# A change to a kernel

A Trainium2 kernel in raw Bass. Each change is traced through the code before it is run; then its result is given, and at the end why.

## The inputs

From the reference program:

~~~python
kernel_name = 'mk_hybrid_d1_jaxref_r8_c4e386'
~~~

The reference program's inputs, by name, type and shape:

~~~text
L0_attn_a_x: float32 [8, 512, 128]
L0_attn_a_W: float32 [400, 128]
L0_attn_b_Wq: float32 [128, 128]
L0_attn_b_Wk: float32 [128, 128]
L0_attn_b_Wv: float32 [128, 128]
L0_attn_b_Wgamma: float32 [128, 16]
L0_attn_b_Wf: float32 [128, 16]
L0_attn_b_Wg1: float32 [128, 8]
L0_attn_b_Wg2: float32 [8, 128]
L0_attn_b_Wo: float32 [128, 128]
L0_attn_b_norm_w: float32 [128]
L0_ffn_w_red: float32 [128, 16]
L0_ffn_wg: float32 [8, 16]
L0_ffn_w1: float32 [8, 128, 512]
L0_ffn_b1: float32 [8, 512]
L0_ffn_w2: float32 [8, 512, 128]
L0_ffn_b2: float32 [8, 128]
~~~

## The kernel

This version passes the check below. Parts that the changes do not touch are left out, as marked.

~~~python
from contextlib import ExitStack
import concourse.bass as bass
from concourse import mybir
F32 = mybir.dt.float32
BF16 = mybir.dt.bfloat16
I32 = mybir.dt.int32
ALU = mybir.AluOpType
ACT = mybir.ActivationFunctionType
AX = mybir.AxisListType
RMAX = bass.bass_isa.ReduceOp.max
P = 128
B, T, C = 8, 512, 128
H, HD = 16, 8
# ... lines 14 to 43 left out
CH = 8
NCH = T // CH
EPS_K = 1e-12
def attention(nc, x, xin, W, fs, keep, w_red, wg, b1, b2):
    with ExitStack() as ctx:
        def sb(name, shape, dt=F32):
            return ctx.enter_context(nc.sbuf_tensor("a_" + name, shape, dt))
# ... lines 51 to 56 left out
        wn = sb("wn", [P, 4, C])
# ... lines 58 to 134 left out
        TURN, QK, VALUES, SUMS, DECAY = 4, 6, 9, 15, 22
# ... lines 136 to 141 left out
        def _(sp):
# ... lines 143 to 145 left out
            def features(bb, k):
                for c, done in enumerate(("split_hi", "split_mid", "split_lo")):
                    sp.wait_ge(s[done], 2 * bb + 2)
                    for t, at in enumerate((Q_AT, K_AT)):
                        sp.dma_start(scratch[k, t, :, at[c], :],
                                     parts[:, t, c, :].unsqueeze(1).broadcast_to([P, len(range(NPARTS)[at[c]]), T]))\
# ... lines 152 to 187 left out
        def _(pool):
            st = 0
            def step(ins):
                nonlocal st
                st += 1
                ins.then_inc(s["c_step"], 1)
                pool.wait_ge(s["c_step"], st)
# ... lines 195 to 198 left out
            pool.wait_ge(s["c_step"], st)
# ... lines 200 to 206 left out
            pool.wait_ge(s["c_step"], st)
# ... lines 208 to 213 left out
            pool.wait_ge(s["c_step"], st)
# ... lines 215 to 225 left out
            pool.wait_ge(s["c_step"], st)
            pool.sem_inc(s["consts"], 1)
            def values_off(bb, k, j, first=False):
# ... lines 229 to 236 left out
                pool.tensor_tensor(
                    vo[:, vo_at(j, j + 1):vo_at(j, j + 1) + n, :, :],
                    vd[:, k, j, :, :].unsqueeze(1).broadcast_to([P, n, NP, 18]),
                    reach[:, :, j, j:NM - 1].rearrange("p a i -> p i a").unsqueeze(3)
                    .broadcast_to([P, n, NP, 18]), ALU.mult).then_inc(s["vo_done"], 1)
# ... lines 242 to 263 left out
            def add_half(b, k, hf):
                step = 5 * (2 * b + hf)
                pool.wait_ge(s["fin_step"], step + 3)
                pool.tensor_tensor(y[:, :, :, :], acc[:, :, :, 0:HD],
                                   rnorm[:, :, :].unsqueeze(3).broadcast_to([P, 16, 2, HD]), ALU.mult)\
# ... lines 269 to 354 left out
        def _(act):
            act.dma_start(wn[:, 0:3, :], W[0:3 * C, :].rearrange("(j p) c -> p j c", p=P)).then_inc(s["w_in"], 16)
            act.dma_start(wn[0:H, 3, :], W[3 * C:3 * C + H, :]).then_inc(s["w_in"], 16)
            act.wait_ge(s["w_in"], 32)
            act.activation(sq[:, :], wn[:, 0, :], ACT.Square, accum_out=wss[:, 0:1]).then_inc(s["guard_step"], 1)
            act.activation(dia_sb[:, 0, 0:C], wn[:, 1, :], ACT.Square, accum_out=wss[:, 1:2]).then_inc(s["guard_step"], 1)
# ... lines 361 to 364 left out
            def turned(bb):
                act.wait_ge(s["xnT_ps"], bb + 1)
                act.wait_ge(s["v_ps"], bb)
                act.activation(xnT[:, :], M0[:, :], ACT.Copy).then_inc(s["xnT_sb"], 1)
            def split_high(bb, t):
                act.wait_ge(s["qk_ps"], 2 * bb + t + 1)
                act.wait_ge(s["parts_out"], 96 * bb)
                act.activation(parts[:, t, 0, :], (M0, M1)[t][:, :], ACT.Copy).then_inc(s["split_hi"], 1)
            def split_mid(bb, t):
                act.wait_ge(s["split_rest"], 2 * bb + t + 1)
                act.activation(parts[:, t, 1, :], rest[:, t, :], ACT.Copy).then_inc(s["split_mid"], 1)
            def values(bb, k, q, first=False):
# ... lines 377 to 382 left out
                for par in range(2):
                    lo, hi = L * par, L * par + L
                    act.activation(
                        vd[lo:hi, k, 4 * q:4 * q + 4, :, 9 * par:9 * par + HD],
                        (M0, M1)[q][lo:hi, 0:288].rearrange("p (m c) -> p m c", c=72)[:, :, 0:64]
                        .rearrange("p m (a d) -> p m a d", d=HD), ACT.Copy).then_inc(s["v_sb"], 1)
# ... lines 389 to 417 left out
            def off_copy(b, hf):
# ... lines 419 to 421 left out
                act.activation(off_sb[:, hf, :], pOff[:, :], ACT.Copy).then_inc(s["off_done"], 1)
# ... lines 423 to 462 left out
            act.activation(here[:, 1:NM, :], here[:, 0:1, :].broadcast_to([KC, NM - 1, P]), ACT.Copy)\
                .then_inc(s["consts"], 1)
            act.activation(there[:, :, 1:NM, :], there[:, :, 0:1, :].broadcast_to([KC, NP, NM - 1, L]), ACT.Copy)\
# ... lines 466 to 483 left out
        def _(dve):
# ... lines 485 to 535 left out
            dve.tensor_scalar(wn[:, 0, :], wn[:, 0, :], guard[:, 1:2], None, ALU.mult).then_inc(s["w_scaled"], 1)
            def normalize(bb, first=False):
# ... lines 538 to 540 left out
                for i in range(TT):
                    j = TT * bb + i
                    dve.tensor_scalar(xn[:, i, :], x[:, bass.ds(j, 1), :].rearrange("p a c -> p (a c)"),
                                       mv[:, bass.ds(j, 1), 0:1].rearrange("p a c -> p (a c)"),
                                       rstd[:, 0, bass.ds(j, 1)], ALU.subtract, ALU.mult).then_inc(s["xn_done"], 1)
# ... lines 546 to 588 left out
            def reach_sums(bb):
# ... lines 590 to 594 left out
                dve.tensor_tensor(reach[:, :, :, :], b_cum[:, :, :].unsqueeze(2).broadcast_to([P, NP, NM, NM]),
                                  tail[:, :, :].unsqueeze(3).broadcast_to([P, NP, NM, NM]), ALU.add)\
# ... lines 597 to 617 left out
            def finish(b, k, hf, part):
# ... lines 619 to 627 left out
                if part == 0:
                    et = e_tok[:, k, :].rearrange("p (a x) -> p a x", x=4)[:, :, 2 * hf:2 * hf + 2].unsqueeze(3)\
                        .broadcast_to([P, 16, 2, 9])
# ... lines 631 to 635 left out
                if part == 3:
                    dve.tensor_tensor(y[:, :, :, :], acc[:, :, :, 0:HD],
                                      rnorm[:, :, :].unsqueeze(3).broadcast_to([P, 16, 2, HD]), ALU.mult)\
                        .then_inc(s["fin_step"], 1)
                if part == 4:
                    xs = x[:, bass.ds(TT * b, TT), :].rearrange("p i (a c) -> p (i a) c", c=32)[:, :, 16 * hf:16 * hf + 16]
# ... lines 642 to 716 left out
        def _(pe):
# ... lines 718 to 724 left out
            for j in range(3):
                pe.transpose(M0[:, P * j:P * j + P], wn[:, j, :], ident[:, :])
            pe.transpose(M0[:, 384:400], wn[0:H, 3, :], ident[0:H, 0:H]).then_inc(s["guard_step"], 1)
# ... lines 728 to 766 left out
            def decay_sums(bb, m):
# ... lines 768 to 780 left out
                pe.matmul(M[:, :].rearrange("p (a t) -> p a t", t=L), ident_b[:, :],
                          never[:, :].unsqueeze(1).broadcast_to([P, NP, L]), start=False, stop=True)\
                    .then_inc(s["decay_ps"], 1)
            def scores(b, k, n):
# ... lines 785 to 790 left out
                for Q in range(4):
                    p = 2 * Q + hf
                    at = L * (end - first) * (Q % 2)
                    for par in range(2):
                        lo, hi = L * par, L * par + L
                        ins = pe.matmul(pS[lo:hi, 2 * (n % 2) + Q // 2, at:at + L * (end - first)],
# ... lines 797 to 799 left out
            def attend(b, k, n):
# ... lines 801 to 813 left out
                for i in range(first, end):
                    for Q in range(4):
                        p = 2 * Q + hf
                        lo, hi = 32 * Q, 32 * Q + 18
                        wi = w[:, Q, L * (i - first):L * (i - first) + L]
# ... lines 819 to 889 left out
def experts(nc, x, xs_dram, ys_dram, s, keep, f, w_red, wg, w1, b1, w2, b2, out):
    with ExitStack() as ctx:
        def sb(name, shape, dt=F32):
            return ctx.enter_context(nc.sbuf_tensor(f"f{f}_" + name, shape, dt))
# ... lines 894 to 908 left out
        before = keep["before"]
# ... lines 910 to 970 left out
        def _(sp):
# ... lines 972 to 978 left out
            def ffn(f):
                sp.wait_ge(s["til_step"], 9 * f + 1)
                for e in range(E):
                    end = sp.value_load(fill[0:1, e:e + 1], min_val=0, max_val=(E - 1) * AREA + B * T)
                    sp.dma_start(xs_dram[f][bass.ds(end, ST), :].rearrange("(p a) c -> p (a c)", p=P),
# ... lines 984 to 987 left out
                def load(r, q):
                    j = SLOTS * r + q
                    g = NS * f + j
                    row = sp.value_load(rows[0:1, bass.ds(j, 1)], min_val=0, max_val=SPARE_ROW)
# ... lines 992 to 997 left out
                    sp.dma_start(xs[:, q, :, :], xs_dram[f][bass.ds(row, ST), :]
# ... lines 999 to 1001 left out
                    sp.dma_start(w1s[:, q, :], w1[bass.ds(e, 1), :, :].rearrange("e p f -> p (e f)"))\
# ... lines 1003 to 1005 left out
                    sp.dma_start(w2s[:, q, :, :], w2[bass.ds(e, 1), :, :].rearrange("e (k p) d -> p (e k) d", p=P))\
                        .then_inc(ws_in[q], 16)
                    sp.dma_start(bias[:, q, :], biasT[:, bass.ds(e, 1), :].rearrange("p e k -> p (e k)")).then_inc(ws_in[q], 16)
# ... lines 1009 to 1029 left out
        def _(pool):
            def ffn(f):
# ... lines 1032 to 1034 left out
                for i in range(NT):
# ... lines 1036 to 1038 left out
                    pool.indirect_dma_start(xs_dram[f][:, :], bass.IndirectOffsetOnAxis(ap=pos[:, i:i + 1], axis=0),
                                            xa[:, i, :], None).then_inc(s["scat_done"], 16)
                def give_back(r, q):
                    pool.wait_ge(s["o_sb"], NS * f + SLOTS * r + q + 1)
                    pool.sem_inc(s["give"], 1)
                    for a in range(NC2):
                        pool.indirect_dma_start(ys_dram[f][:, :], bass.IndirectOffsetOnAxis(ap=who[:, q, a:a + 1], axis=0),
# ... lines 1046 to 1053 left out
        def _(act):
# ... lines 1055 to 1057 left out
            def ffn(f):
                act.wait_ge(s["f_consts"], 1)
                act.activation(grid(oh, 0)[:, :, 0], area_at[:, :], ACT.Copy).then_inc(s["carry"], 1)
# ... lines 1061 to 1064 left out
                def turned(g):
# ... lines 1066 to 1069 left out
                    act.activation(rT[:, g % 2, :], (bA, bB)[g % 2][:, :], ACT.Copy).then_inc(s["rT_sb"], 1)
                def carry(g):
# ... lines 1072 to 1075 left out
                    act.activation(grid(oh, g + 1)[:, :, 0], grid(cinc, g)[:, :, tiles_of(g)], ACT.Copy).then_inc(s["carry"], 1)
# ... lines 1077 to 1087 left out
                def x_copy(r, q, late=True):
# ... lines 1089 to 1092 left out
                    act.activation(xsT[:, q % 2, :], bA[:, 0:ST], ACT.Copy).then_inc(s["x_sb"], 1)
# ... lines 1094 to 1116 left out
        def _(dve):
# ... lines 1118 to 1166 left out
            def choose(g):
# ... lines 1168 to 1170 left out
                tb = top[:, at].unsqueeze(2).broadcast_to([P, n, E])
# ... lines 1172 to 1177 left out
                dve.tensor_tensor(hit[:, at, :], hit[:, at, :], pref[:, :].unsqueeze(1).broadcast_to([P, n, E]),
# ... lines 1179 to 1184 left out
                dve.tensor_tensor(grid(oh, g)[:, :, 1:], pref[:, :].unsqueeze(2).broadcast_to([P, E, n]),
                                  first[:, at].unsqueeze(1).broadcast_to([P, E, n]), ALU.is_equal)\
# ... lines 1187 to 1205 left out
            def tiles():
# ... lines 1207 to 1216 left out
                step(dve.tensor_tensor(more[:, :, :], total.unsqueeze(2).broadcast_to([P, E, nk]), k_at[:, :, :],
# ... lines 1218 to 1221 left out
                step(dve.tensor_tensor(past[:, :, :], tile_at[:, :].unsqueeze(2).broadcast_to([P, NS, E]),
                                       ends[:, :].unsqueeze(1).broadcast_to([P, NS, E]), ALU.is_ge))
                step(dve.tensor_tensor(past_r[:, :, :], past[:, :, :],
                                       rest_e[:, :].unsqueeze(1).broadcast_to([P, NS, E]), ALU.mult))
# ... lines 1226 to 1401 left out
def delta_rule(nc, x, row_in, counted, Wq, Wk, Wv, Wgamma, Wf, Wg1, Wg2, Wo, norm_w):
    with ExitStack() as ctx:
        def sb(name, shape, dt=F32):
            return ctx.enter_context(nc.sbuf_tensor("d_" + name, shape, dt))
# ... lines 1406 to 1413 left out
        for n in """cc_step c_consts stat_done rstd_step rstd_ready cw_in cn_done
            p_ps p_sb kp_done kd_ps gp_ps fg_in v_in knorm_sq knorm_step
            fg_sig decay_step prod_done sums_done qk_red w_step kpp_sb chain fetched act_step po_mul sum_ps o_red o_last
            gate_sig wo_step ot_ps oy_ps ost_step o_rstd o_sqrt ost_done""".split():
            s[n] = sem("d_" + n)
        (k_in, k_in_0), (q_in, q_in_0), (cs_ps, cs_ps_0) = counted
        og_done = [sem(f"og_done{k}") for k in range(2)]
        cq_out, cf_out = ([sem(f"{n}{k}") for k in range(2)] for n in ("cq_out", "cf_out"))
        o_out = [(cq_out[k], 8 * B) for k in range(2)] + [(cf_out[k], 16 * B) for k in range(2)]
        ident = sb("ident", [P, P])
        ones = sb("ones", [P, P])
        stats = sb("stats", [P, NT, 6])
        mv = sb("mv", [P, NT, 2])
        rstd = sb("rstd", [P, 4, NT])
        wqkv = sb("wqkv", [P, 3, C])
        wfg = sb("wfg", [P, 2 * H + HD])
        wg2 = sb("wg2", [2 * H + HD, C])
        wo = sb("wo", [P, C])
        nw = sb("nw", [P, 1])
        wo_c = sb("wo_c", [P, C])
        og = sb("og", [P, 3, T])
        eps_ln = sb("eps_ln", [P, 1])
        gate = sb("gate", [P, B, T])
        Q = sb("Q", [P, HD, CH, NCH])
        K = sb("K", [P, HD, CH, NCH])
        W = sb("W", [P, HD, CH, NCH])
        V = sb("V", [P, HD, CH, NCH])
        fg = sb("fg", [P, 2, T])
        alpha = sb("alpha", [P, T])
        beta = sb("beta", [P, T])
        G = sb("G", [P, CH, CH + 1, NCH])
        LL = sb("LL", [P, CH, CH, NCH])
        QQ = sb("QQ", [P, CH, CH, NCH])
        pb_d = sb("pb_d", [P, CH * HD * NCH])
        pb_p = sb("pb_p", [P, CH * HD * NCH])
        cn = pb_d[:, 0:2 * T].rearrange("p (k i c) -> p k i c", k=2, c=C)
        act3 = (og, pb_d[:, 2 * T:5 * T].rearrange("p (i t) -> p i t", t=T))
        cT = (pb_p[:, 0:T], pb_p[:, T:2 * T])
        fgl = (pb_p[0:2 * H, 2 * T:3 * T], pb_p[0:2 * H, 3 * T:4 * T])
        O = LL[:, :, :, :].rearrange("p j i c -> p (j i c)").rearrange("p (d t) -> p d t", t=T)
        og_flat = og[:, :, :].rearrange("p i t -> p (i t)")
        n_pu = HD * CH * (HD + 1)
        pu = og_flat[:, 0:2 * n_pu].rearrange("p (a v j k) -> p a v j k", a=2, v=HD, j=CH)
        ahead = og_flat[:, 2 * n_pu:2 * n_pu + 4 * CH * HD].rearrange("p (a i x) -> p a i x", a=2, i=2)
        g_flat = G[:, :, :, :].rearrange("p j i c -> p (j i c)")
        ob_a = g_flat[:, n_pu:n_pu + B * T // 2].rearrange("p (b t) -> p b t", b=B)
        ob_b = g_flat[:, n_pu + B * T // 2:n_pu + 3 * B * T // 4].rearrange("p (b t) -> p b t", b=B)
# ... lines 1461 to 1466 stand in the diff
        omv = sb("omv", [P, NT, 2])
        ors = sb("ors", [P, 2, NT])
        c0 = psum("c0", [P, T])
        c1 = psum("c1", [P, T])
        c2 = psum("c2", [P, T])
        c3 = psum("c3", [P, T])
        c4 = psum("c4", [P, T])
        c5 = psum("c5", [P, T])
        c6 = psum("c6", [P, T])
        c7 = psum("c7", [P, T])
        S = [t[:, 0:HD * HD].rearrange("p (v k) -> p v k", k=HD) for t in (c0, c1)]
        X = [t[:, 0:HD * CH].rearrange("p (v j) -> p v j", j=CH) for t in (c2, c3)]
        block = ctx.enter_context(nc.Block())
        def item(kind, b):
            at = 5 * b + 1 + ("q", "T", "k", "v", "f").index(kind)
            if kind == "T":
                return at - 5 if b else 0
            return at - 1 if b == B - 1 and kind != "q" else at
        def bank(kind, b):
            return (c0, c1, c2)[item(kind, b) % 3]
        N_ITEMS = item("f", B - 1) + 1
        pick = LL[:, :, :, :].rearrange("p j i c -> p (j i c)")[:, 0:2 * P - H]
        kd_in = [G[:, :, :, :].rearrange("p j i c -> p (j i c)")[:, 2304 * k:2304 * k + 2304] for k in range(2)]
        kd_sum = ((c3[:, :], 0), (c4[:, :], 512), (c6[:, :], 1024), (c7[:, 0:256], 1536), (c5[:, :], 1792))
        rn_of = W[:, :, :, :].rearrange("p d j c -> p (d j c)")
        N_KK = 5
        QK = [(j, lo, min(4, j + 1 - lo)) for j in range(CH) for lo in range(0, j + 1, 4)]
        banks = (c0, c1, c2, c3, c4, c5, c6, c7)
        def slot(k):
            return (c0, c1, c2, c5, c6, c7)[k // 2][:, 256 * (k % 2):256 * (k % 2) + 256]
        def qk_total(k, n):
            return slot(k)[:, 0:NCH * n].rearrange("p (i c) -> p i c", c=NCH)
        KW = [(i, lo, min(4, CH - lo)) for i in range(CH - 1) for lo in range(i, CH, 4)]
        PIECES = [("qk",) + p for p in QK] + [("kw",) + p for p in KW]
        KW_AT = len(QK)
        def held(g, n):
            return (pb_d, pb_p)[g // 2 % 2][:, 2048 * (g % 2):2048 * (g % 2) + 512 * n]
        def kw_total(i):
            return banks[3 + i % 2]
        UNITS = [(0, 0), (1, 0), (0, 1), (1, 1), (2, 0), (2, 1), (3, 0), (3, 1)]
# ... lines 1507 to 1515 left out
        def _(sp):
# ... lines 1517 to 1530 left out
            def relayout():
                for b in range(B):
# ... lines 1533 to 1540 left out
                    if b == 5:
                        to_heads(0, Q, 0, 4, q_in)
# ... lines 1543 to 1549 left out
                to_heads(0, Q, 4, 8, q_in)
                to_heads(2, V, 0, 4, s["v_in"])
                to_heads(2, V, 4, 8, s["v_in"])
            def back():
                o_rows = o_dram.rearrange("b (h d) t -> (b h) d t", d=HD)
                for k, (lo, hi, groups) in enumerate(((0, T // 2, 8), (T // 2, 3 * T // 4, 12), (3 * T // 4, T, 16))):
                    sp.wait_ge(s["o_red"], groups)
                    if k == 2:
                        sp.wait_ge(s["o_last"], 2)
                    sp.dma_start(o_rows[:, :, lo:hi], O[:, :, lo:hi]).then_inc(o_out[k][0], 16)
                    sp.wait_ge(o_out[k][0], o_out[k][1] + 16)
                    if k == 0:
                        for q in range(4):
                            sp.dma_start(ob_a[:, 2 * q:2 * q + 2, :],
                                         o_dram[2 * q:2 * q + 2, :, lo:hi].rearrange("b p t -> p b t"))\
                                .then_inc(row_in[q], 16)
                    else:
                        for h in range(2):
                            sp.dma_start((ob_b, ob_c)[k - 1][:, 4 * h:4 * h + 4, :],
                                         o_dram[4 * h:4 * h + 4, :, lo:hi].rearrange("b p t -> p b t"))\
                                .then_inc(row_in[2 * k + 2 + h], 16)
            relayout()
            back()
        @block.gpsimd
        def _(pool):
            st = 0
            def step(ins):
                nonlocal st
                st += 1
                ins.then_inc(s["cc_step"], 1)
                pool.wait_ge(s["cc_step"], st)
            step(pool.memset(ident[:, :], 0.0))
            step(pool.memset(ones[:, :], 1.0 / C))
            step(pool.memset(eps_ln[:, :], EPS_LN))
            step(pool.memset(pick[:, :], 0.0))
            step(pool.memset(pick[:, P - H:P], 1.0))
            step(pool.affine_select(out=pick[:, P - H:P], in_=pick[:, P - H:P], compare_op=ALU.is_ge, fill=0.0,
                                    base=0, pattern=[[-HD, H]], channel_multiplier=1))
            step(pool.affine_select(out=pick[:, P - H:P], in_=pick[:, P - H:P], compare_op=ALU.is_ge, fill=0.0,
                                    base=HD - 1, pattern=[[HD, H]], channel_multiplier=-1))
            step(pool.memset(QQ[:, :, :, :].rearrange("p j i c -> p (j i c)"), 0.0))
            pool.affine_select(out=ident[:, :], in_=ident[:, :], compare_op=ALU.not_equal, fill=1.0,
                               base=0, pattern=[[-1, P]], channel_multiplier=1).then_inc(s["c_consts"], 1)
# ... lines 1593 to 1604 stand in the diff
                pool.tensor_tensor(po[:, 8:16],
                                   QQ[:, :, :, bass.ds(c, 1)].rearrange("p j i c -> p i (j c)").unsqueeze(3)
# ... lines 1607 to 1612 stand in the diff
                for a in range(8):
                    outputs(r, a)
            for a in range(8):
# ... lines 1616 to 1622 stand in the diff
                        .then_inc(og_done[0], 1)
        @block.scalar
        def _(act):
            act.wait_ge(s["rstd_step"], 1)
            act.activation(rstd[:, 2, :], rstd[:, 1, :], ACT.Sqrt).then_inc(s["rstd_step"], 1)
            def turned(b):
                act.wait_ge(s["p_ps"], item("T", b) + 1)
                act.activation(cT[b % 2].rearrange("p (j c) -> p j c", j=CH),
                               bank("T", b)[:, :].rearrange("p (c j) -> p j c", j=CH), ACT.Copy).then_inc(s["p_sb"], 1)
            def silu(i, b):
                kind = "qkv"[i]
                act.wait_ge(s["p_ps"], item(kind, b) + 1)
                act.activation(act3[b % 2][:, i, :], bank(kind, b)[:, :], ACT.Silu).then_inc(s["p_sb"], 1)
            turned(0)
            for b in range(B):
                if b >= 2:
                    act.wait_ge(cf_out[b % 2], 32 * (b // 2))
                    act.wait_ge(cq_out[b % 2], 16 * (b // 2))
                    act.wait_ge(s["kp_done"], b - 1)
                silu(0, b)
                if b + 1 < B:
                    turned(b + 1)
                silu(1, b)
                silu(2, b)
                act.wait_ge(s["p_ps"], item("f", b) + 1)
                act.activation(gate[2 * H:2 * H + HD, b, :].rearrange("p (c j) -> p c j", j=CH),
                               bank("f", b)[2 * H:2 * H + HD, :].rearrange("p (j c) -> p c j", j=CH), ACT.Copy)
                act.activation(fgl[b % 2], bank("f", b)[0:2 * H, :], ACT.Copy).then_inc(s["p_sb"], 1)
            act.wait_ge(s["kd_ps"], B)
            act.activation(rn_of[:, T:2 * T], c5[:, :], ACT.Sqrt).then_inc(s["knorm_sq"], 1)
# ... lines 1653 to 1658 stand in the diff
                    .then_inc(s["kpp_sb"], 1)
            act.wait_ge(s["kpp_sb"], CH - 1)
            def keep_out(r, a, chunks=4):
                g = 2 * r + a
                act.wait_ge(s["sum_ps"], g + 1)
                act.activation(O[:, :, bass.ds(4 * CH * g, CH * chunks)],
                               (c5, c6)[a][:, 0:64 * chunks].rearrange("p (t v) -> p v t", v=HD), ACT.Copy)\
                    .then_inc(s["o_red"], 1)
            def fetch(c, at):
                act.activation(g_ahead[:, at:at + 1], G[:, CH - 1, 0, bass.ds(c, 1)], ACT.Copy)
                act.activation(ahead[:, at, 0].rearrange("p (k j) -> p k j", k=HD),
                               K[:, :, :, bass.ds(c, 1)].rearrange("p k j c -> p k (j c)"), ACT.Copy)
                act.activation(pu[:, at, :, :, HD], V[:, :, :, bass.ds(c, 1)].rearrange("p v j c -> p v (j c)"), ACT.Copy)
                act.activation(ahead[:, at, 1].rearrange("p (j k) -> p j k", j=CH),
                               W[:, :, :, bass.ds(c, 1)].rearrange("p d j c -> p j (d c)"), ACT.Copy)\
                    .then_inc(s["fetched"], 1)
            def serve(r, a, last=False):
                c = 8 * r + a
                early = isinstance(r, int) and 8 * r + a < 2
                act.wait_ge(s["chain"], 4 * c + 2)
                act.activation(ps[:, :, :, CH], S[a % 2], ACT.Copy, scale=g_ahead[:, a % 2:a % 2 + 1])\
                    .then_inc(s["act_step"], 1)
                if not early:
                    act.wait_ge(s["po_mul"], 2 * c - 3)
                act.activation(s_sb[:, a % 2].rearrange("p k v -> p v k"), S[a % 2], ACT.Copy)\
                    .then_inc(s["act_step"], 1)
                if not (last and a == 7):
                    act.wait_ge(s["act_step"], 3 * c + 1)
                    fetch(c + 1, (a + 1) % 2)
                act.wait_ge(s["chain"], 4 * c + 4)
                if not early:
                    act.wait_ge(s["po_mul"], 2 * c - 2)
                act.activation(x_sb[:, a % 2].rearrange("p j v -> p v j"), X[a % 2], ACT.Copy)\
                    .then_inc(s["act_step"], 1)
            def gate_of(b):
                act.wait_ge(s["gp_ps"], b + 1)
                act.activation(gate[:, b, :], (c4, c7)[b % 2][:, :], ACT.Sigmoid).then_inc(s["gate_sig"], 1)
            def round_of(r, first=False, last=False):
                for a in range(8):
# ... lines 1698 to 1715 left out
        def _(dve):
# ... lines 1717 to 1741 left out
            def key_products(b):
                k = act3[b % 2][:, 1, :].rearrange("p (j c) -> p j c", j=CH)
                to = kd_in[b % 2]
                def square(lo, j, i, n):
                    dve.tensor_tensor(to[:, lo:lo + NCH * n * n].rearrange("p (j i c) -> p j i c", j=n, i=n),
                                      k[:, j:j + n, :].unsqueeze(2).broadcast_to([P, n, n, NCH]),
                                      k[:, i:i + n, :].unsqueeze(1).broadcast_to([P, n, n, NCH]), ALU.mult)
# ... lines 1749 to 1767 left out
            def product(g):
# ... lines 1769 to 1771 left out
                if kind == "kw":
                    dve.tensor_tensor(held(g, n).rearrange("p (i d c) -> p i d c", d=HD, c=NCH),
                                      LL[:, j, lo:lo + n, :].unsqueeze(2).broadcast_to([P, n, HD, NCH]),
                                      K[:, :, lo:lo + n, :].rearrange("p d i c -> p i d c"), ALU.mult)\
                        .then_inc(s["prod_done"], 1)
                else:
                    dve.tensor_tensor(held(g, n).rearrange("p (d i c) -> p d i c", d=HD, c=NCH),
                                      K[:, :, lo:lo + n, :], Q[:, :, j:j + 1, :].broadcast_to([P, HD, n, NCH]), ALU.mult)\
                        .then_inc(s["prod_done"], 1)
            dn = 0
            def dstep(ins):
                nonlocal dn
                dn += 1
                ins.then_inc(s["decay_step"], 1)
                dve.wait_ge(s["decay_step"], dn)
            f, gm, rn = fg[:, 0, :], fg[:, 1, :], rn_of[:, T:2 * T]
            fj = f.rearrange("p (j c) -> p j c", j=CH)
            aj = alpha[:, :].rearrange("p (j c) -> p j c", j=CH)
# ... lines 1790 to 1797 left out
            dstep(dve.scalar_tensor_tensor(alpha[:, :], f, -1.0, f, ALU.mult, ALU.mult))
            dstep(dve.tensor_tensor(alpha[:, :], alpha[:, :], gm, ALU.mult))
            dstep(dve.tensor_copy(G[:, 0, 0, :], fj[:, 0, :]))
            dve.wait_ge(s["knorm_step"], 2)
            dstep(dve.tensor_copy(G[:, :, :, :].rearrange("p j i c -> p (j i) c")[:, 1:CH * CH + CH:CH + 2, :],
                                  rn.rearrange("p (j c) -> p j c", j=CH)))
            dstep(dve.tensor_tensor(alpha[:, :], alpha[:, :], rn, ALU.mult))
            for j in range(1, CH):
                dstep(dve.tensor_tensor(G[:, j, 0:j + 1, :], G[:, j - 1, 0:j + 1, :],
                                        fj[:, j:j + 1, :].broadcast_to([P, j + 1, NCH]), ALU.mult))
            dstep(dve.tensor_copy(bj[:, 0, :], aj[:, 0, :]))
            dstep(dve.tensor_tensor(bj[:, 1:CH, :], aj[:, 1:CH, :], G[:, 0:CH - 1, 0, :], ALU.mult))
            for j in range(1, CH):
                dve.tensor_tensor(LL[:, j, 0:j, :], G[:, j - 1, 1:j + 1, :], aj[:, j:j + 1, :].broadcast_to([P, j, NCH]),
                                  ALU.mult).then_inc(s["decay_step"], 1)
# ... lines 1813 to 1815 left out
            dve.wait_ge(s["decay_step"], dn)
            def key_sums(at, j, i, n):
                dve.tensor_tensor(LL[:, j:j + n[0], i:i + n[1], :],
                                  at.rearrange("p (j i c) -> p j i c", j=n[0], i=n[1]),
                                  LL[:, j:j + n[0], i:i + n[1], :], ALU.mult).then_inc(s["qk_red"], 1)
            key_sums(c3[:, :], 4, 0, (2, 4))
            key_sums(c4[:, :], 6, 0, (2, 4))
            key_sums(c6[:, 0:256], 2, 0, (2, 2))
            key_sums(c6[:, 256:512], 6, 4, (2, 2))
            pairs = LL[:, :, :, :].rearrange("p j i c -> p (j i) c")[:, CH:CH * CH:2 * CH + 2, :]
            dve.tensor_tensor(pairs, c7[:, 0:256].rearrange("p (j c) -> p j c", c=NCH), pairs, ALU.mult)\
                .then_inc(s["qk_red"], 1)
            dve.wait_ge(s["p_ps"], N_ITEMS)
            dve.wait_ge(k_in, k_in_0 + 48)
            dve.wait_ge(q_in, q_in_0 + 32)
            for g in range(4):
                product(g)
            dve.wait_ge(s["knorm_step"], 2)
            dve.tensor_tensor(W[:, :, :, :].rearrange("p d j c -> p d (j c)"), K[:, :, :, :].rearrange("p d j c -> p d (j c)"),
                              beta[:, :].unsqueeze(1).broadcast_to([P, HD, T]), ALU.mult).then_inc(s["w_step"], 1)
            wn = 1
            dve.wait_ge(s["qk_red"], N_KK)
            dve.wait_ge(s["w_step"], wn)
            for i in range(1, CH - 1):
                m = CH - 1 - i
                t = og[:, 0:2, :].rearrange("p a t -> p (a t)")[:, 0:NCH * m * i]\
                    .rearrange("p (j l c) -> p j l c", l=i, c=NCH)
                dve.wait_ge(s["w_step"], wn)
                dve.tensor_tensor(t, LL[:, i + 1:CH, i:i + 1, :].broadcast_to([P, m, i, NCH]),
                                  LL[:, i:i + 1, 0:i, :].broadcast_to([P, m, i, NCH]), ALU.mult).then_inc(s["w_step"], 1)
                dve.wait_ge(s["w_step"], wn + 1)
                dve.tensor_tensor(LL[:, i + 1:CH, 0:i, :], LL[:, i + 1:CH, 0:i, :], t, ALU.add).then_inc(s["w_step"], 1)
                wn += 2
                product(3 + i)
            product(10)
            product(11)
            dve.wait_ge(s["w_step"], wn)
            for i in range(CH - 1):
                dve.tensor_tensor(LL[:, i, i + 1:CH, :], LL[:, i + 1:CH, i, :], G[:, CH - 1, i + 2:CH + 1, :], ALU.mult)\
                    .then_inc(s["w_step"], 1)
            dve.tensor_copy(LL[:, :, :, :].rearrange("p j i c -> p (j i) c")[:, 0:CH * CH:CH + 1, :],
                            G[:, CH - 1, 1:CH + 1, :]).then_inc(s["w_step"], 1)
            wn += CH
# ... lines 1859 to 1869 stand in the diff
                dve.wait_ge(s["sums_done"], (k | 1) + 1)
                dve.tensor_tensor(QQ[:, j, lo:lo + n, :], qk_total(k, n), G[:, j, lo + 1:lo + n + 1, :], ALU.mult)\
                    .then_inc(s["qk_red"], 1)
            dve.wait_ge(s["qk_red"], N_KK + len(QK))
            for i in range(1, CH):
                m = CH - i
                t = og[:, 0:2, :].rearrange("p a t -> p (a t)")[:, 0:NCH * m * i]\
                    .rearrange("p (j l c) -> p j l c", l=i, c=NCH)
                if KW_AT + 4 + i < len(PIECES):
                    product(KW_AT + 4 + i)
                dve.wait_ge(s["w_step"], wn)
                dve.tensor_tensor(t, QQ[:, i:CH, i:i + 1, :].broadcast_to([P, m, i, NCH]),
                                  LL[:, i:i + 1, 0:i, :].broadcast_to([P, m, i, NCH]), ALU.mult).then_inc(s["w_step"], 1)
                dve.wait_ge(s["w_step"], wn + 1)
                dve.tensor_tensor(QQ[:, i:CH, 0:i, :], QQ[:, i:CH, 0:i, :], t, ALU.add).then_inc(s["w_step"], 1)
                wn += 2
            dve.wait_ge(s["prod_done"], len(PIECES))
            dve.tensor_tensor(K[:, :, CH - 1, :], K[:, :, CH - 1, :],
                              G[:, CH - 1, CH:CH + 1, :].broadcast_to([P, HD, NCH]), ALU.mult).then_inc(s["w_step"], 1)
            wn += 1
            dve.wait_ge(s["w_step"], wn)
            dve.wait_ge(s["v_in"], 32)
            dve.wait_ge(s["kpp_sb"], CH - 1)
            def chain(r, a):
                c = 4 * r + a
                n = 4 * c
                at = a % 2
                k_c = ahead[:, at, 0].rearrange("p (k j) -> p k j", k=HD)
                w_c = ahead[:, at, 1].rearrange("p (j k) -> p j k", j=CH)
                dve.wait_ge(s["fetched"], c + 1)
                dve.wait_ge(s["chain"], n + 1)
                dve.tensor_tensor(pu[:, at, :, :, 0:HD], w_c.unsqueeze(1).broadcast_to([P, HD, CH, HD]),
                                  S[at].unsqueeze(2).broadcast_to([P, HD, CH, HD]), ALU.mult)\
                    .then_inc(s["chain"], 1)
                if not (isinstance(r, int) and 4 * r + a < 2):
                    dve.wait_ge(s["act_step"], 3 * c - 3)
                dve.wait_ge(s["chain"], n + 2)
                dve.tensor_reduce(X[at], pu[:, at], AX.X, ALU.add).then_inc(s["chain"], 1)
                dve.wait_ge(s["chain"], n + 3)
                dve.tensor_tensor(ps[:, :, :, 0:CH], k_c.unsqueeze(1).broadcast_to([P, HD, HD, CH]),
                                  X[at].unsqueeze(2).broadcast_to([P, HD, HD, CH]), ALU.mult).then_inc(s["chain"], 1)
                dve.wait_ge(s["act_step"], 3 * c + 1)
                dve.wait_ge(s["chain"], n + 4)
                dve.tensor_reduce(S[1 - at], ps[:, :, :, :], AX.X, ALU.add).then_inc(s["chain"], 1)
            dve.memset(c0[:, 0:HD * HD], 0.0).then_inc(s["w_step"], 1)
            dve.wait_ge(s["w_step"], wn + 1)
            dve.sem_inc(s["chain"], 1)
            for a in range(4):
                chain(0, a)
            with dve.Fori(1, NCH // 4) as r:
                for a in range(4):
                    chain(r, a)
            def last_sum(a):
                c = NCH - 4 + a
                dve.wait_ge(s["po_mul"], 2 * c + 2)
                dve.tensor_reduce(O[:, :, CH * c:CH * c + CH].rearrange("p v j -> p j v"),
                                  products_of(NCH // 4 - 1, a).rearrange("p k j v -> p j v k"), AX.X, ALU.add)\
                    .then_inc(s["o_last"], 1)
            def gated(t, k, h, at):
                b4 = slice(4 * h, 4 * h + 4)
                dve.wait_ge(row_in[2 * k + 2 + h], 32)
                dve.tensor_tensor(t[:, b4, :], t[:, b4, :], gate[:, b4, at:at + P], ALU.mult).then_inc(og_done[1], 1)
            def moments(u):
                tp = turned_in[u % 3]
                dve.wait_ge(s["ot_ps"], u + 1)
                for k in range(4):
                    ins = dve.bn_stats(ost[:, 4 * u + k, :], tp[:, P * k:P * k + P])
                ins.then_inc(s["stat_done"], 1)
                dve.wait_ge(s["stat_done"], 2 * NT + u + 1)
                for k in range(4):
                    ins = dve.bn_aggr(omv[:, 4 * u + k, :], ost[:, 4 * u + k, :])
                ins.then_inc(s["ost_step"], 1)
            def add_in(u):
                i, h = UNITS[u]
                yp = mapped_in[u % 3]
                at = slice(4 * u, 4 * u + 4)
                dve.wait_ge(s["o_sqrt"], u + 1)
                dve.reciprocal(ors[:, 1, at], ors[:, 0, at]).then_inc(s["o_rstd"], 1)
                dve.wait_ge(s["oy_ps"], u + 1)
                dve.wait_ge(s["o_rstd"], u + 1)
                for k in range(4):
                    j = TT * (4 * h + k) + i
# ... lines 1952 to 1958 stand in the diff
            for h in range(2):
                gated(ob_b, 1, h, T // 2)
            for u in range(1, len(UNITS)):
                if u == 6:
                    for h in range(2):
                        gated(ob_c, 2, h, 3 * T // 4)
                moments(u)
                add_in(u - 1)
            add_in(len(UNITS) - 1)
        @block.tensor
        def _(pe):
            pe.wait_ge(s["c_consts"], 1)
            pe.wait_ge(s["cw_in"], 144)
            def room(kind, b):
                n = item(kind, b)
                if n >= 3:
                    pe.wait_ge(s["p_sb"], n - 2)
            def turn(b):
                room("T", b)
                pe.wait_ge(s["cn_done"], TT * b + TT)
                for i in range(TT):
                    ins = pe.transpose(bank("T", b)[:, P * i:P * i + P], cn[:, b % 2, i, :], ident[:, :])
                ins.then_inc(s["p_ps"], 1)
            def project(kind, b, rows, w):
                room(kind, b)
                pe.wait_ge(s["p_sb"], item("T", b) + 1)
                pe.matmul(bank(kind, b)[0:rows, :], w, cT[b % 2], start=True, stop=True).then_inc(s["p_ps"], 1)
            def key_sums(b):
                pe.wait_ge(s["kp_done"], b + 1)
                for to, lo in kd_sum:
                    ins = pe.matmul(to, pick[:, P - H - H * b:2 * P - H - H * b], kd_in[b % 2][:, lo:lo + to.shape[1]],
                                    start=(b == 0), stop=(b == B - 1))
                ins.then_inc(s["kd_ps"], 1)
            turn(0)
            for b in range(B):
                project("q", b, P, wqkv[:, 0, :])
                if b + 1 < B:
                    turn(b + 1)
                project("k", b, P, wqkv[:, 1, :])
                project("v", b, P, wqkv[:, 2, :])
# ... lines 1999 to 2003 left out
            def sums(g):
                kind, j, lo, n = PIECES[g]
                pe.wait_ge(s["prod_done"], g + 1)
# ... lines 2007 to 2018 left out
            pe.wait_ge(s["wo_step"], 1)
            pe.matmul(c7[:, 2 * C:3 * C], ones[:, :], wo[:, :], start=True, stop=True).then_inc(cs_ps, 1)
            for g in range(len(PIECES)):
                if g == 6:
                    pe.wait_ge(s["qk_red"], N_KK)
                    pe.wait_ge(s["knorm_sq"], 1)
                if g == 10:
                    pe.wait_ge(s["wo_step"], 2)
                sums(g)
            pe.wait_ge(s["qk_red"], N_KK + len(QK))
            pe.wait_ge(s["kpp_sb"], CH - 1)
            def add_up(r, a, chunks=4):
                g = 2 * r + a
                pe.wait_ge(s["po_mul"], 8 * g + 2 * chunks)
                if not (isinstance(r, int) and r == 0):
                    pe.wait_ge(s["o_red"], g - 1)
                po = (pb_p, pb_d)[a][:, 0:1024 * chunks].rearrange("p (c k x) -> p k c x", k=16, x=64)
                for k in range(16):
                    ins = pe.matmul((c5, c6)[a][:, 0:64 * chunks].rearrange("p (c x) -> p c x", x=64), ident[:, :],
                                    po[:, k], start=(k == 0), stop=(k == 15))
                ins.then_inc(s["sum_ps"], 1)
            def map_unit(u):
                i, h = UNITS[u]
                tp, yp = turned_in[u % 3], mapped_in[u % 3]
                if i < 2:
                    pe.wait_ge(og_done[0], 2 * h + 2)
                else:
                    pe.wait_ge(og_done[1], 2 * (i - 2) + h + 1)
                if u == 1:
                    pe.wait_ge(s["chain"], 4 * NCH + 1)
                    pe.wait_ge(s["act_step"], 3 * NCH)
                if u >= 3:
                    pe.wait_ge(s["ost_step"], u - 2)
                for k in range(4):
                    ins = pe.transpose(tp[:, P * k:P * k + P], o_tile(i, 4 * h + k), ident[:, :])
                ins.then_inc(s["ot_ps"], 1)
                if u >= 3:
                    pe.wait_ge(s["ost_done"], u - 2)
                for k in range(4):
                    ins = pe.matmul(yp[:, P * k:P * k + P], o_tile(i, 4 * h + k), wo_c[:, :], start=True, stop=True)
# ... lines 2059 to 2065 stand in the diff
                gate_of(b)
            add_up(0, 0)
            for b in range(6, B):
                gate_of(b)
            add_up(0, 1)
            with pe.Fori(1, NCH // 8 - 1) as r:
                for a in range(2):
                    add_up(r, a)
            add_up(NCH // 8 - 1, 0)
            map_unit(0)
            add_up(NCH // 8 - 1, 1, chunks=2)
            for u in range(1, len(UNITS)):
                map_unit(u)
def build(nc, xin, W, Wq, Wk, Wv, Wgamma, Wf, Wg1, Wg2, Wo, norm_w, w_red, wg, w1, b1, w2, b2, out):
    with ExitStack() as ctx:
        def sb(name, shape, dt=F32):
            return ctx.enter_context(nc.sbuf_tensor(name, shape, dt))
        def sem(name):
            return ctx.enter_context(nc.semaphore(name))
        xs_dram = [nc.dram_tensor(f"xs_dram{i}", [E * AREA, C + 1], F32, kind="Internal").ap() for i in range(2)]
        ys_dram = [nc.dram_tensor(f"ys_dram{i}", [B * T + SLOTS * ST, C], F32, kind="Internal").ap() for i in range(2)]
        x = sb("x", [P, NT, C])
        s = {}
        for n in """f_consts fc_step stat_done root_done rstd_step xnf_done
            rT_ps rT_sb carry rank_step id_done who_done give lg_ps lg_step lg_exp rank_ps pos_step pos_done til_step fill_done rows_done
            zero_done scat_done x_ps x_sb h_ps h_sb y_ps y_sb o_ps o_sb add_done
            x_out fw_in wg_step wgT_ps wgT_sb""".split():
            s[n] = sem("f_" + n)
        for n, m in (("xs_in", SLOTS), ("ws_in", SLOTS), ("ys_out", SLOTS), ("row_in", B)):
            s[n] = [sem(f"f_{n}{k}") for k in range(m)]
        keep = {
            "ident": sb("ident", [P, P]),
            "before": sb("before", [P, P]),
            "ones": sb("ones", [P, P]),
            "blank": sb("blank", [P, NC2, C + 1]),
            "w_gate": sb("w_gate", [P, E]),
            "pref": sb("pref", [P, E]),
            "restart_e": sb("restart_e", [P, 2, E * (1 + GT)]),
            "tile_at": sb("tile_at", [P, NS]),
            "area_at": sb("area_at", [P, E]),
# ... lines 2106 to 2137 left out
~~~

## The check

Each version is built for the chip and then run in the instruction-level simulator with its race detector on. The run must end, and the outputs must be finite and agree with the reference within bounds. A version can fail by a data race, a semaphore race, a deadlock, NaN or inf, wrong values, a read of memory that it has not written, or a refusal by the build. The simulator fills memory that was never written with NaN and refuses most reads of bytes that still belong to an earlier tile.

## Change 1, to the kernel above

~~~diff
--- before.py
+++ after.py
@@ -1461,6 +1461,7 @@
         ob_c = fg[:, :, :].rearrange("p i t -> p (i t)").rearrange("p (b t) -> p b t", b=B)
         ps = G[:, :, :, :].rearrange("p j i c -> p (j i c)")[:, 0:n_pu].rearrange("p (v k j) -> p v k j", v=HD, k=HD)
         g_ahead = sb("g_ahead", [P, 2])
+        qd = sb("qd", [P, 2, HD, CH])
         s_sb = sb("s_sb", [P, 2, HD, HD])
         x_sb = sb("x_sb", [P, 2, CH, HD])
         ost = sb("ost", [P, NT, 6])
@@ -1593,12 +1594,16 @@
             def outputs(r, a):
                 c = 8 * r + a
                 po = products_of(a // 4, a % 4)
+                pool.tensor_tensor(qd[:, a % 2], Q[:, :, :, bass.ds(c, 1)].rearrange("p k j c -> p k (j c)"),
+                                   alpha[:, :].rearrange("p (j c) -> p j c", j=CH)[:, :, bass.ds(c, 1)]
+                                   .rearrange("p j c -> p (j c)").unsqueeze(1).broadcast_to([P, HD, CH]), ALU.mult)\
+                    .then_inc(s["cc_step"], 1)
+                pool.wait_ge(s["cc_step"], st + 1 + c)
                 pool.wait_ge(s["act_step"], 3 * c + 2)
                 if a % 4 == 0 and not (isinstance(r, int) and r == 0):
                     pool.wait_ge(s["sum_ps"], 2 * r + a // 4 - 1)
                 pool.tensor_tensor(po[:, 0:8],
-                                   Q[:, :, :, bass.ds(c, 1)].rearrange("p k j c -> p k (j c)").unsqueeze(3)
-                                   .broadcast_to([P, HD, CH, HD]),
+                                   qd[:, a % 2].unsqueeze(3).broadcast_to([P, HD, CH, HD]),
                                    s_sb[:, a % 2].unsqueeze(2).broadcast_to([P, HD, CH, HD]), ALU.mult)\
                     .then_inc(s["po_mul"], 1)
                 pool.wait_ge(s["act_step"], 3 * c + 3)
@@ -1607,6 +1612,8 @@
                                    .broadcast_to([P, CH, CH, HD]),
                                    x_sb[:, a % 2].unsqueeze(2).broadcast_to([P, CH, CH, HD]), ALU.mult)\
                     .then_inc(s["po_mul"], 1)
+            pool.wait_ge(s["gate_sig"], 1)
+            pool.wait_ge(q_in, q_in_0 + 32)
             for a in range(8):
                 outputs(0, a)
             with pool.Fori(1, NCH // 8 - 1) as r:
@@ -1616,7 +1623,7 @@
                 outputs(NCH // 8 - 1, a)
                 if a < 4:
                     if a == 0:
-                        pool.wait_ge(s["gate_sig"], B)
+                        pool.wait_ge(s["gate_sig"], B + 1)
                     pool.wait_ge(row_in[a], 32)
                     two = slice(2 * a, 2 * a + 2)
                     pool.tensor_tensor(ob_a[:, two, :], ob_a[:, two, :], gate[:, two, 0:T // 2], ALU.mult)\
@@ -1653,6 +1660,9 @@
             act.wait_ge(s["fg_in"], 32)
             act.activation(fg[:, :, :].rearrange("p a t -> p (a t)"), fg[:, :, :].rearrange("p a t -> p (a t)"),
                            ACT.Sigmoid).then_inc(s["fg_sig"], 1)
+            act.wait_ge(s["decay_step"], 7 + 2 * (CH - 1))
+            act.activation(alpha[:, :].rearrange("p (j c) -> p j c", j=CH), G[:, :, 0, :], ACT.Copy)\
+                .then_inc(s["gate_sig"], 1)
             for i in range(CH - 1):
                 act.wait_ge(s["sums_done"], KW_AT + max(k for k, p in enumerate(KW) if p[0] == i) + 1)
                 act.activation(K[:, :, i, :], kw_total(i)[:, :].rearrange("p (d c) -> p d c", d=HD), ACT.Copy)\
@@ -1859,11 +1869,6 @@
             dve.wait_ge(s["w_step"], wn)
             for g in range(KW_AT, KW_AT + 3):
                 product(g)
-            dve.wait_ge(s["prod_done"], KW_AT)
-            dve.tensor_tensor(Q[:, :, :, :], Q[:, :, :, :],
-                              G[:, :, 0, :].unsqueeze(1).broadcast_to([P, HD, CH, NCH]), ALU.mult)\
-                .then_inc(s["w_step"], 1)
-            wn += 1
             product(KW_AT + 3)
             product(KW_AT + 4)
             for k, (j, lo, n) in enumerate(QK):
@@ -1952,7 +1957,7 @@
                     ins = dve.scalar_tensor_tensor(x[:, j, :], yp[:, P * k:P * k + P], ors[:, 1, 4 * u + k:4 * u + k + 1],
                                                    x[:, j, :], ALU.mult, ALU.add)
                 ins.then_inc(s["ost_done"], 1)
-            dve.wait_ge(s["gate_sig"], B)
+            dve.wait_ge(s["gate_sig"], B + 1)
             last_sum(2)
             moments(0)
             last_sum(3)
@@ -2059,7 +2064,7 @@
                 ins.then_inc(s["oy_ps"], 1)
             def gate_of(b):
                 if b >= 2:
-                    pe.wait_ge(s["gate_sig"], b - 1)
+                    pe.wait_ge(s["gate_sig"], b)
                 pe.matmul((c4, c7)[b % 2][:, :], wg2[2 * H:2 * H + HD, :], gate[2 * H:2 * H + HD, b, :],
                           start=True, stop=True).then_inc(s["gp_ps"], 1)
             for b in range(6):
~~~

### Trace

1. The hunks in order.
 - `qd = sb("qd", [P, 2, HD, CH])`: new SBUF buffer, two slots of 64 fp32, 512 bytes per partition.
 - `outputs` on gpsimd: new multiply of `Q` by `alpha` into `qd[:, a % 2]`, increment and wait on `cc_step`; the first `po` product reads `qd` in place of `Q`.
 - Before the output loop: waits `gate_sig >= 1` and `q_in >= q_in_0 + 32`.
 - gpsimd tail: the `gate_sig` wait goes from `B` to `B + 1`.
 - scalar: wait `decay_step >= 7 + 2 * (CH - 1)`, copy `G[:, :, 0, :]` into `alpha`, increment `gate_sig`.
 - vector: the in-place `Q` multiply, its `prod_done` wait, its `w_step` increment and `wn += 1` go away.
 - vector before `last_sum(2)`: `gate_sig` wait becomes `B + 1`.
 - tensor `gate_of`: wait goes from `b - 1` to `b`.

2. `qd` adds 512 bytes, which is small, and the total cannot be formed from the printed lines. It aliases nothing. In `outputs`, `Q[:, :, :, ds(c,1)]` becomes [P,8,8]. `alpha` viewed [P,8,64], cut at c and merged, is [P,8], then broadcast to [P,8,8]. The output `qd[:, a % 2]` is [P,8,8]. The broadcast axis is k and the kept axis is j, which matches the old `G[:, :, 0, :].unsqueeze(1)` over d. All operands are in SBUF, so gpsimd may use them.

3. Is the `cc_step` target right? The steps on gpsimd are memset `ident`, `ones`, `eps_ln`, `pick`, `pick`, two `affine_select` on `pick`, and memset `QQ`: 8. The last `affine_select` increments `c_consts`, not `cc_step`. So `st` = 8. For c = 0 the wait is 9, after one new increment. In the loop, r = 1, a = 0 gives c = 8, wait 17, after nine new increments. r = 6, a = 7 gives c = 55, wait 64, after 56. The last, r = 7, a = 7, gives c = 63, wait 72, after 64. Each wait needs every increment so far, so no other set meets it.

4. Can the new write of `qd[:, a % 2]` at trip c overtake the read by trip c-2? Try `act_step` first: trip c-1 ended with a wait for 3(c-1)+3 = 3c, behind which the scalar side had waited `po_mul >= 2(c-1)-2 = 2c-4`. The reader at c-2 is `po_mul` number 2(c-2)+1 = 2c-3. That path falls short by one.

5. The other path is `cc_step`. gpsimd program order is: `qd` c-2, first `po` product c-2, second, `qd` c-1, wait `cc_step >= st + 1 + (c-1)`, ..., `qd` c. The multiply into `qd` at c-1 is behind the reader in the queue. The Trainium skill, "GPSIMD Engine Reference", says that each core starts the next instruction only once its own share of the previous one is done, and that an instruction completes when all eight cores are done. So completion of `qd` c-1 implies that the read at c-2 is over, and that completion is waited for before trip c. With one slot this would fail; with two it closes. The read after write in the same trip is closed by the `cc_step` wait itself.

6. Who writes `alpha` and `Q` before gpsimd reads them? `Q` comes from `to_heads(0, Q, 0, 4, q_in)` and `to_heads(0, Q, 4, 8, q_in)`. The vector engine already uses `q_in_0 + 32` for the same data, and the new wait copies it. With the vector multiply gone, no later writer of `Q` is printed. `alpha` comes from the scalar copy, whose increment is the one waited on in `gate_sig >= 1`.

7. Is that increment really the first on `gate_sig`? On scalar it stands ahead of the `kpp_sb` loop, and `gate_of` for the gates belongs with the rounds after it. One engine makes all printed increments, in order, so value 1 can only mean the `alpha` copy.

8. Does `decay_step >= 21` cover all old uses of `alpha`? The visible increments: two into `alpha`, the `G[:, 0, 0, :]` copy, the diagonal copy, `alpha * rn` make 5; the `G` loop adds 7; two into `bj` make 14; the `LL` loop adds 7, giving 21. The last reader of `aj` is the `LL` op with j = 7, number 21. Lines 1790 to 1797 are left out. A hidden `dstep` there would make 21 come one early. The printed increments alone form 7 + 2·7, which fits the constant, and the norm work there has its own `knorm_step`. `G[:, :, 0, :]` is final by increment 12: the diagonal copy touches flat rows 1, 11, 21, ..., 71, none a multiple of 9.

9. Is column 0 of `G` overwritten while scalar copies it? `ps` is `G` flat 0 to 575, exactly row j = 0. Vector writes `ps` only in `chain`, after `kpp_sb >= CH - 1`. Those increments are on later scalar instructions; the Trainium skill, "PSUM — Partial Sum Buffer", calls the ScalarE queue strict FIFO and says engine-attached updates fire on completion. So the copy is behind them. Scalar's own `ps` write comes after `chain >= 2`. The DMA into `ob_a`, flat from 576, waits for `o_red` groups much later.

10. Could the scalar wait on `decay_step` hang? The decay chain needs `knorm_sq` and `fg_sig`, both issued by scalar above the new wait. The printed decay lines wait on nothing scalar does below it. PE needs `knorm_sq` at g = 6, also above. The `kpp_sb` loop is only later, so no cycle appears.

11. The removed vector block. `wn` loses one and `w_step` loses one increment, so `w_step >= wn` in the `QQ` loop still asks for every increment so far. The removed `prod_done >= KW_AT` guarded qk products reading `Q` against the in-place write; with no write it guards nothing of `Q`. Does a neighbour lean on it? The `QQ` multiplies wait `sums_done >= (k | 1) + 1`. The scratch `t` in `og` was last read by adds covered by the earlier `w_step` wait. The `K` row CH-1 multiply waits for all of `prod_done`. Slot reuse in `held` is guarded in lines 1769 to 1771, left out and unchanged.

12. Does a later reader want the scaled `Q`? The qk products took unscaled `Q` before and still do. Only `outputs` took the scaled one, and `qd` now holds Q[k,j,c]·G[j,0,c], the same fp32 product.

13. The `gate_sig` thresholds. `gate_of(2)` on PE now waits 2: the copy and gate 0, which frees `c4`. For b = 7 it waits 7: the copy and gates 0 to 5, so `c7` is free of gate 5. The final waits of `B + 1` = 9 mean all eight gates. Each matches the old meaning plus one.

14. `po` writes keep their `act_step` and `sum_ps` waits. The new multiply runs before them but touches only `Q`, `alpha` and `qd`, so running early harms nothing.

15. Weighing: no fault follows from the printed lines. The riskiest new access is the reuse of `qd[:, a % 2]` on gpsimd, closed by `pool.wait_ge(s["cc_step"], st + 1 + c)` of the preceding trip. Next is the overwrite of `alpha`, closed by the `decay_step` wait as far as the visible count goes. The forecast is that the version passes, with the remaining doubt in the omitted `decay_step` lines.

Verdict before the run: it passes the check (chance of passing: 88 in 100).

### Result

The version passed the check. It also gave the right result on a Trainium2 chip.

## Why change 1 passed

A near version failed with a data race:

~~~text
RaceCondition: Single-core race (core 0)
READ(d_Q) without proper synchronization with prior op WRITE(d_Q) that updates f_zero_done to 64, but this READ only waited on f_zero_done >= 48. The prior op is SDMA packets on HWDGE queue of SP (qSPDynamicHW) engines 0,1,2,3,4,5,6,7,8,9,10,11,12,13,14,15 (#273 on engine 0).
Prior Instruction I-10358 :  SP DMACopy wait:S[cq_out1]>=64 out=[dt.float32@d_Q_set+262144:[[4096, 64], [1, 4096]]] in=[dt.float32@head_dram_set+262144:[[4096, 64], [1, 4096]]] queue=qSPDynamicHW mode=Copy oob_is_err=True cce_op=AluOpType.bypass single_packet=False ant_dge_precooked=False  update:S[f_zero_done]+=16
[cut]
~~~

From that version to this one:

~~~diff
--- before.py
+++ after.py
@@ -1614,4 +1614,5 @@
                     .then_inc(s["po_mul"], 1)
             pool.wait_ge(s["gate_sig"], 1)
+            pool.wait_ge(q_in, q_in_0 + 32)
             for a in range(8):
                 outputs(0, a)
~~~

The easiest place to break is the first read of `Q` on gpsimd. Before the change, `po[:, 0:8]` read `Q` behind `act_step >= 3 * c + 2`. That wait leads back through scalar's wait on `chain` to vector, which had waited `q_in_0 + 32`. The new multiply into `qd` stands above the `act_step` wait, so it loses that path.

`gate_sig >= 1` does not replace it. The `alpha` copy waits for `decay_step`, and vector makes those increments before its own `q_in` wait. The line that holds is `pool.wait_ge(q_in, q_in_0 + 32)`.

The near version differs only by that line. Its message says that a READ(d_Q) waited for `f_zero_done >= 48`, while the DMA write raises it to 64. The write starts at offset 262144 with 64 rows of 4096; a `Q` row is 8·8·64 = 4096 elements, so this is the second half, likely `to_heads(0, Q, 4, 8, q_in)`. The message does not name the reader; the multiply into `qd` is the likely one. That `q_in` is `f_zero_done` with `q_in_0` = 32 is inferred from the 64.

The rule comes from the Trainium skill's DMA page: only the full increment shows that the data landed.

The trace in hindsight. The forecast was right. Step 6 decided it, by finding `q_in_0 + 32` for `Q`. It closed by likeness to vector's wait and did not show that the old protection ran through `act_step`. Step 14's "running early harms nothing" holds only with that wait, as the near version shows. Step 15 ranked `qd` reuse and `alpha` above the access that actually broke.

The counts hold: 8 steps, waits 9, 17, 64 and 72, and 5 + 7 + 2 + 7 = 21. Step 5's "With one slot this would fail" is not run.

Steps 7 and 8 rested on left-out lines: where `gate_of` is called, and any hidden `dstep`. The passing check settles that neither gave a fault there; the chip run gave the right result.

To carry over. When a new instruction reads an operand above the wait that used to precede its first read on that engine, trace which DMA completion that wait carried indirectly, and check that a wait for the full count now stands before the new read.
